# A change to a kernel

A Trainium2 kernel in raw Bass. Each change is traced through the code before it is run; then its result is given, and at the end why.

## The inputs

From the reference program:

~~~python
kernel_name = 'mk_flamingo_gated_d4_seqx_r8_8a6472'
~~~

The reference program's inputs, by name, type and shape:

~~~text
x: float32 [4, 512, 128]
ctx_1024: float32 [4, 77, 128]
mask_BxSxS2_bk0: bool [4, 512, 77]
mask_Bx1x1xS2_bf1: bool [4, 1, 1, 77]
g_xattn: float32 [4]
g_ffn: float32 [4]
L0_xattn_Wq: float32 [128, 128]
L0_xattn_bq: float32 [128]
L0_xattn_Wk: float32 [128, 128]
L0_xattn_bk: float32 [128]
L0_xattn_Wv: float32 [128, 128]
L0_xattn_bv: float32 [128]
L0_xattn_Wo: float32 [128, 128]
L0_xattn_bo: float32 [128]
L0_ffn_router_w: float32 [128, 8]
L0_ffn_router_b: float32 [8]
L0_ffn_expert_w: float32 [8, 128, 128]
L0_ffn_expert_b: float32 [8, 128]
L1_xattn_Wq: float32 [128, 128]
L1_xattn_Wk: float32 [128, 128]
L1_xattn_Wv: float32 [128, 128]
L1_xattn_gq: float32 [128]
L1_xattn_bq: float32 [128]
L1_xattn_gk: float32 [128]
L1_xattn_bk: float32 [128]
L1_xattn_gv: float32 [128]
L1_xattn_bv: float32 [128]
L1_ffn_gate_w: float32 [8, 128]
L1_ffn_wg: float32 [8, 512, 128]
L1_ffn_bg: float32 [8, 512]
L1_ffn_wi: float32 [8, 512, 128]
L1_ffn_bi: float32 [8, 512]
L1_ffn_wo: float32 [8, 128, 512]
L1_ffn_bo: float32 [8, 128]
L2_xattn_Wq: float32 [128, 1024]
L2_xattn_bq: float32 [1024]
L2_xattn_Wk: float32 [128, 1024]
L2_xattn_bk: float32 [1024]
L2_xattn_Wv: float32 [128, 1024]
L2_xattn_bv: float32 [1024]
L2_xattn_Wo: float32 [1024, 128]
L2_xattn_bo: float32 [128]
L2_ffn_g1: float32 [128]
L2_ffn_Wq: float32 [128, 128]
L2_ffn_Wdkv: float32 [128, 64]
L2_ffn_Wuk: float32 [64, 128]
L2_ffn_Wuv: float32 [64, 128]
L2_ffn_Wo: float32 [128, 128]
L2_ffn_g2: float32 [128]
L2_ffn_gate_w: float32 [128, 8]
L2_ffn_w1: float32 [8, 128, 256]
L2_ffn_w2: float32 [8, 256, 128]
L3_xattn_w_q: float32 [128, 128]
L3_xattn_b_q: float32 [128]
L3_xattn_w_k: float32 [128, 128]
L3_xattn_b_k: float32 [128]
L3_xattn_w_v: float32 [128, 128]
L3_xattn_b_v: float32 [128]
L3_xattn_w_o: float32 [128, 128]
L3_xattn_b_o: float32 [128]
L3_ffn_Wp1: float32 [128, 128]
L3_ffn_bp1: float32 [128]
L3_ffn_Wp2: float32 [128, 8]
L3_ffn_bp2: float32 [8]
L3_ffn_W1: float32 [8, 128, 256]
L3_ffn_b1: float32 [8, 256]
L3_ffn_W2: float32 [8, 256, 128]
L3_ffn_b2: float32 [8, 128]
L3_ffn_Wo: float32 [128, 128]
L3_ffn_bo: float32 [128]
~~~

## The kernel

This version passes the check below. Parts that the changes do not touch are left out, as marked.

~~~python
import numpy as np
import concourse.bass as bass
from concourse import mybir
from contextlib import ExitStack
F32 = mybir.dt.float32
BF16 = mybir.dt.bfloat16
F16 = mybir.dt.float16
I32 = mybir.dt.int32
U8 = mybir.dt.uint8
ALU = mybir.AluOpType
ACT = mybir.ActivationFunctionType
AX = mybir.AxisListType
B, S, D = 4, 512, 128
KEYS = 77
H, HD = 16, 8
HD2 = 64
P = 128
TB = S // P
NT = B * TB
HK = H * KEYS
RG = 4
GK = H // RG * KEYS
CK = B * KEYS
NC = -(-HK // P)
# ... lines 25 to 32 left out
PIECES = 3
BANK = 512
NEG = -3.0e38
SEL = HID2 + J2 + J2 * D + 1
# ... lines 37 to 49 left out
X0, F0, X1, F1, X2, MLA, MOE, X3, F3 = range(9)
KV1 = 2
ROUNDS = {X0: 1, F0: 1, X1: 2, F1: 1, X2: 1, MLA: 2, MOE: 1, X3: 1, F3: 1}
TURNED = {X0: 1, F0: 1, X1: 2, F1: 1, X2: 1, MLA: 1, MOE: 0, X3: 1, F3: 1}
def before(table, s, kv):
    return sum(B * table[i] for i in range(s)) + (kv if s > X1 else 0)
ROUND0 = {s: before(ROUNDS, s, KV1) + (KV1 if s == X1 else 0) for s in range(9)}
TURN0 = {s: before(TURNED, s, 1) + (1 if s == X1 else 0) + (B - 1 if s == X0 else 0) for s in range(9)}
X_NEW = {X0: NT, F0: NT, X1: NT, F1: 2 * B, X2: NT, MLA: B, MOE: NT * E, X3: NT, F3: B}
XNEW0 = {s: 2 + sum(X_NEW[i] for i in range(s)) for s in range(10)}
# ... lines 60 to 69 stand in the diff
BY_DVE = FOLDS // 3
EARLY = 3
HALVES = 2 * B
AHEAD = 2
# ... lines 74 to 76 left out
UNITS, QUADS, WAYS = 2 * B, 4 * B, 4
# ... lines 78 to 80 left out
HOLD = 4
# ... lines 82 to 85 left out
PART = ((0, 116), (116, 115), (231, KEYS))
HELD = ((0, 0), (0, 1), (1, 1), (1, 2), (2, 3))
# ... lines 88 to 92 left out
    for name, every, offset, first, count in (("keys", 16, -20, 1, B), ("queries", 16, -18, 1, B), ("values", 16, -6, 0, B),
                                              ("turn", 4, -3, 0, QUADS), ("out", 8, 15, 0, UNITS),
                                              ("mix", 16, 24, 0, B), ("write", 16, 27, 0, B),
                                              ("rows", 16, 35, 0, 2), ("rows", 16, 32, 2, 3), ("rows", 16, 35, 3, B),
                                              ("route", 16, 38, 0, 2), ("route", 16, 44, 2, 3), ("route", 16, 38, 3, B)):
# ... lines 98 to 109 left out
class Tile:
    def __init__(self, g, u, k):
        self.k = k
        self.n = k if g is None else g * u + k
        self.group = k // TB if g is None else (g + k // TB if u == TB else None)
    def slot(self, m):
        return self.k % m
def skewed_loop(eng, steps, total, unroll):
# ... lines 118 to 139 left out
GROUPS = {
# ... lines 141 to 161 left out
def build(nc, x_in, packed, w_ffn1, w_moe, w_mla, split2, w_ffn3, rope, mask1, mask3, normed1, sums1, out):
    ctx = ExitStack()
    with ctx:
        def sb(name, shape, dt=F32):
            return ctx.enter_context(nc.sbuf_tensor(name, shape, dt))
        def sem(name):
            return ctx.enter_context(nc.semaphore(name))
        W = sb("W", [P, PACKED])
        def w(name, rows=P):
            a, n = PLACE[name]
            return W[0:rows, a:a + n]
        x = sb("x", [P, NT, D])
        FT = sb("FT", [P, B * S])
# ... lines 175 to 177 left out
        qs = sb("qs", [P, 2, P])
        KBD = sb("KBD", [P, B, HK])
        KBG = KBD[:, :, :].rearrange("p b n -> p (b n)")[:, 0:B * GK].rearrange("p (b n) -> p b n", b=B)
        VW = sb("VW", [P, B, NC, D])
        VBD = sb("VBD", [P, HK])
        att = sb("att", [P, 4, HK])
        PT = sb("PT", [P, 2, NC, P])
        C = sb("C", [P, B * HK])
# ... lines 186 to 190 left out
        tg = sb("tg", [P, 8])
# ... lines 192 to 199 left out
        mx = sb("mx", [P, 2, H])
        rs = sb("rs", [P, 2, H])
        ri = sb("ri", [P, 2, H])
        rec = sb("rec", [P, TB, RG, 2])
        w_all = sb("w_all", [P, NT, E])
        hp_s = sb("hp_s", [P, B])
# ... lines 206 to 211 left out
        G = att[:, :, :].rearrange("p a n -> p (a n)")[:, 0:12 * NT * E].rearrange("p (k t e) -> p k t e", k=12, e=E)
# ... lines 213 to 233 left out
        kv_rows = [KBD_flat[0:KEYS, 2100 + r * TB * D:2100 + (r + 1) * TB * D].rearrange("p (t d) -> p t d", d=D)
                   for r in range(KV1)]
# ... lines 236 to 262 left out
        mneg = C[:, 0:NT * KEYS].rearrange("p (t k) -> p t k", k=KEYS)
        rope_a, rope_b = PT[:, 0, 4:8, :].rearrange("p c n -> p (c n)"), PT[:, 1, 0:4, :].rearrange("p c n -> p (c n)")
        VH = VW_flat[:, 0:B * 3 * P].rearrange("p (b j g r) -> p b j g r", b=B, j=3, r=32)
        OH = VW_flat[:, 1536:1536 + B * 3 * 32].rearrange("p (b j r) -> p b j r", b=B, j=3)
        bias_h = VW_flat[:, 1920:2048]
        taken_h = VW_flat[:, 2048:2048 + 2 * P].rearrange("p (a n) -> p a n", a=2)
        weighed_h = VW_flat[:, 2304:2304 + 2 * P].rearrange("p (a n) -> p a n", a=2)
        over_sum = VW_flat[:, 2560:2560 + P]
        PH = PT_flat[:, 0:3 * RG * P].rearrange("p (c n) -> p c n", n=P)
# ... lines 272 to 282 left out
        keys, queries = (a.bitcast(BF16).rearrange("p (r g n) -> p r g n", r=HOLD, g=WAYS) for a in stack_at)
# ... lines 284 to 306 left out
        ps = ctx.enter_context(nc.psum_tensor("ps", [P, 8, BANK], F32))
        flat = ps[:, :, :].rearrange("p b n -> p (b n)")
        ld = {g: sem(f"loaded_{g}") for g in list(GROUPS) + ["f1", "moe", "f3", "rope"]}
        consts = sem("consts")
        values_in = sem("values_in")
        tanh_done = sem("tanh_done")
        bf_done = sem("bf_done")
        s_stats, s_aggr, s_ve, s_rstd, s_xn = map(sem, ("stats_done", "aggregated", "var_eps", "rstd_done", "normed"))
        turned, turned_sb = sem("turned"), sem("turned_copied")
        x_new = sem("x_new")
# ... lines 317 to 325 left out
        kbd, vbd, vw_ps, vw_sb, vw_bo = map(sem, ("kbd_done", "vbd_done", "vw_ps", "vw_sb", "vw_bo"))
        fold_ps, fold_act, fold_dve = sem("fold_ps"), sem("fold_act"), sem("fold_dve")
        ctx_sb = sem("ctx_projected")
        staged, scores, scores_read, rowmax, shifted = map(sem, ("q_staged", "scores", "scores_read", "rowmax", "shifted"))
        expd, rowsum, recip, probs, probsT_ps, probsT, attn_out = map(
            sem, ("exp_done", "rowsum", "recip", "probs", "probsT_ps", "probsT", "attn_out"))
        mla_ps, mla_sb, zeros_set, ones_set, mask_set = map(sem, ("mla_ps", "mla_sb", "zeros_set", "ones_set", "mask_set"))
# ... lines 333 to 355 left out
        cross_ps, cross_taken, x_biased = map(sem, ("cross_ps", "cross_taken", "x_biased"))
# ... lines 357 to 360 left out
        def tiles_before(s):
            return LAYER[s] * NT
        def wait(eng, sm, value):
            if isinstance(value, int) and value <= 0:
                return
            eng.wait_ge(sm, value)
# ... lines 367 to 370 left out
        def cols(b, n=S):
            return bass.ds(b * n, n)
        def batch(t, b):
            v = t[:, bass.ds(b, 1)]
            return v.rearrange("p b n -> p (b n)") if len(v.shape) == 3 else v.rearrange("p b c n -> p (b c n)")
        def heads(a):
            return a.rearrange("p (h k) -> p h k", k=KEYS)
        def by_group(a):
            return a.rearrange("p (g h k) -> p g h k", g=RG, k=KEYS)
        def group_scores(s):
            if s == X2:
                return heads(flat[:, 0:HK])
            return ps[:, 0:RG, 0:GK].rearrange("p g (h k) -> p g h k", k=KEYS)
        def over_group_keys(a):
            return a.rearrange("p (g h) -> p g h", g=RG).unsqueeze(3).to_broadcast([P, RG, H // RG, KEYS])
        SPLIT = H - 6
        def over_keys(a):
            return a.unsqueeze(2).to_broadcast([P, H, KEYS])
        def over_part(a):
            return a.unsqueeze(2).to_broadcast([P, SPLIT, KEYS])
# ... lines 391 to 411 left out
        block = ctx.enter_context(nc.Block())
        @block.sync
        def _(sp):
# ... lines 415 to 426 left out
            for g in "bcde":
                a, z = WIDTH[g]
                load(W[:, a:z], packed[:, a:z], g)
                if g == "b":
                    load(mask_u8[:, :].rearrange("p (t k) -> p t k", k=KEYS),
                         mask1.bitcast(U8).rearrange("(t p k) -> p t k", p=P, k=KEYS), "b")
# ... lines 433 to 443 stand in the diff
                sp.wait_ge(sent[r], 16 * len(range(r, SLOTS, SENT)))
            for b in range(B):
                for a in range(K2):
                    rows = bass.ds(a * NT * P + b * S, S)
                    sp.dma_start(back[a][:, b * TB:(b + 1) * TB, :],
                                 sums1[rows, :].rearrange("(t p) d -> p t d", p=P)).then_inc(rows_in[b], 16)
            sp.wait_ge(x_new, XNEW0[X2])
# ... lines 451 to 456 left out
            def stack(side, n):
                b, c = divmod(n, 4)
                sp.wait_ge((k_spilled, q_spilled)[side], 16 * (b + 1))
                for i in range(PIECES):
                    for j in range(PIECES):
                        at = HD * (PIECES * i + j)
                        src = split2[side, b, (i, j)[side], 32 * c:32 * c + 32, :].rearrange("(d g) n -> d g n", g=WAYS)
# ... lines 464 to 486 left out
        def _(pe):
            mm = pe.matmul
            ident = w("ident")
# ... lines 490 to 494 left out
            def turn(nth, rounds, s=None, b=0, bank=7):
# ... lines 496 to 500 left out
                for i in range(TB):
                    src = xn1[:, b * TB + i, 0:D] if s in (F0, F1) else y[:, b * TB + i, :] if s == F3 else xn_at[nth % 2][:, i, :]
# ... lines 503 to 538 left out
            def keys_values(s, part=None):
# ... lines 540 to 556 left out
                else:
# ... lines 558 to 571 left out
                    for b in range(B):
                        if b >= 2:
                            pe.wait_ge(fold_act, FOLDS - BY_DVE + b - 1)
                        for c in range(NC):
                            m = P if c < NC - 1 else LAST
                            k = 3 * (b % 2) + c // 4
                            t = pe.transpose(ps[0:m, k, (c % 4) * D:(c % 4 + 1) * D], VWT[:, b, c * P:c * P + m],
                                             ident)
                        t.then_inc(fold_ps, 1)
# ... lines 581 to 587 stand in the diff
                        for c in range(3):
                            a, z = c * BANK, min((c + 1) * BANK, HK)
                            m = mm(flat[:, a:z], qs[:, t.slot(2), :], batch(KBD, t.group)[:, a:z],
# ... lines 591 to 593 left out
                    else:
                        for g in range(RG):
                            rows = slice(32 * g, 32 * g + 32)
                            m = mm(ps[:, g, 0:GK], qs[rows, t.slot(2), :], batch(KBG, t.group)[rows, :],
                                   start=True, stop=True)
# ... lines 599 to 606 stand in the diff
                            m = P if c < NC - 1 else LAST
# ... lines 608 to 619 stand in the diff
                        for c in range(4 * k, min(4 * k + 4, NC)):
                            m = P if c < NC - 1 else LAST
                            q = mm(attended(s, t), PT[0:m, t.slot(2), c, :],
                                   batch(VW, t.group)[0:m, c * D:(c + 1) * D], start=(c == 0), stop=(c == NC - 1))
                    q.then_inc(attn_out, 1)
                if s != X2:
                    pe.wait_ge(kbd, KEYED[s] + 1)
# ... lines 627 to 633 stand in the diff
                        t = mm(ps[0:m, banks[j], b * P:(b + 1) * P], ctx3[:, b, :, :].rearrange("p i k -> p (i k)")[:, a % 231:a % 231 + m],
                               w(f"{LAYER[s]}wv"), start=True, stop=True)
# ... lines 636 to 647 left out
            def headwise(s, wo):
                n0, m0 = tiles_before(s), HEADS0[s]
                def score(t):
                    pe.wait_ge(shifted, n0 + t + 1)
                    if s == X3 and t % TB == 0:
                        pe.wait_ge(roped, t // TB + 1)
                    if s == X0 and t == 0:
                        pe.wait_ge(q_sb, B)
                    if s == X0 and t >= TB and t % 2 == 0:
                        pe.wait_ge(side_sb, side_query(t // 2) + 1)
                    for g in range(RG):
                        rows = slice(32 * g, 32 * g + 32)
                        m = mm(ps[:, g, 0:GK], FT[rows, t * P:(t + 1) * P], KBG[rows, t // TB, :], start=True, stop=True)
                    m.then_inc(scores, 1)
# ... lines 662 to 664 left out
                def turn_exp(t, parts):
                    pe.wait_ge(expd, n0 + t + 3)
                    for j in parts:
                        a, m = PART[j]
                        pe.wait_ge(probsT, 3 * (n0 + t) + j + 1)
                        if s == X0 and j == 2 and 1 <= t <= 2 * (HALVES - 4):
                            pe.wait_ge(side_sb, t + 4)
                        for g in range(RG):
                            q = pe.transpose(ps[0:m, 4 + j, g * P:(g + 1) * P],
                                             att[:, 2 + t % 2, g * GK + a:g * GK + a + m], ident)
                        q.then_inc(probsT_ps, 1)
                def weigh(t):
                    wait(pe, cross_taken, m0 + t)
                    for j, (a, m) in enumerate(PART):
                        pe.wait_ge(probsT, 3 * (n0 + t) + j + 4)
                        for g in range(RG):
                            mm(ps[32 * g:32 * g + 32, 7, 0:P], VH[0:m, t // TB, j, g, :], PH[0:m, RG * j + g, :],
                               start=(j == 0), stop=False)
                        for g in range(RG):
                            q = mm(ps[32 * g:32 * g + 32, 7, P:2 * P], OH[0:m, t // TB, j, :], PH[0:m, RG * j + g, :],
                                   start=False, stop=(j == 2))
                    q.then_inc(attn_out, 1)
# ... lines 687 to 909 left out
            def turn_q1(b):
                pe.wait_ge(s_xn, TB * (ROUND0[X1] + 2 * (b + 1)))
                pe.wait_ge(turned_sb, TURN0[X1] + B + b)
# ... lines 913 to 918 stand in the diff
            turn_x(2)
            pe.wait_ge(e0_scaled, NT)
            pe.wait_ge(e0_added, NT)
            q1(1)
            turn_x(3)
            q1(2)
# ... lines 925 to 931 stand in the diff
            keys_values(X2)
            prepare(X2, None)
            cross(X2)
            pe.wait_ge(ld["d"], 16)
            def latents(b):
                turned_copied(MLA, b)
                wait(pe, mla_sb, b)
                mm(ps[0:LAT, 6, :], w("mwd"), FT[:, cols(b)], start=True, stop=True).then_inc(mla_ps, 1)
                if b == 0:
                    pe.wait_ge(ld["moe"], 32)
                    mm(ps[:, 4, :], w_q, FT[:, cols(0)], start=True, stop=True).then_inc(first_ps, 1)
# ... lines 943 to 987 left out
            def score(step, way):
                n, g = divmod(step, WAYS)
                t, i = WAYS * step + way, TB - 1 - way
                if g == 0 and way == 0:
                    pe.wait_ge(stacked[n % HOLD], 16 * 2 * PIECES * PIECES * (n // HOLD + 1))
                wait(pe, qk_max, t - RINGS + 1)
                mm(ps[:, 2 * (t % RINGS), 0:(i + 1) * P], queries[0:STACK, n % HOLD, g, i * P:(i + 1) * P],
                   keys[0:STACK, n % HOLD, g, 0:(i + 1) * P], start=True, stop=True).then_inc(qk_ps, 1)
# ... lines 996 to 1069 left out
            def out3(t):
                pe.wait_ge(r3_sb, t.n + 1)
                pe.wait_ge(x_new, t.n + XNEW0[F3])
# ... lines 1073 to 1076 left out
        @block.scalar
        def _(act):
            go = act.activation
# ... lines 1080 to 1085 stand in the diff
                    if bias is not None:
                        t = go(dst, ps[:, turn_bank(s, b), :], ACT.Identity, scale=scale, bias=bias)
                    elif scale is not None:
# ... lines 1089 to 1091 left out
                t.then_inc(turned_sb, 1)
# ... lines 1093 to 1122 left out
            def cross(s, scale):
                n0 = tiles_before(s)
# ... lines 1125 to 1148 stand in the diff
                def evacuate(t):
                    act.wait_ge(attn_out, t.n + n0 + 1)
                    for k in range(3):
                        act.wait_ge(probsT_ps, t.n * 3 + 3 * n0 + k + 7)
                        if k < 2:
                            go(PT[:, t.slot(2), 4 * k:4 * k + 4, :].rearrange("p c n -> p (c n)"), ps[:, k0 + k, :],
                               ACT.Copy).then_inc(probsT, 1)
# ... lines 1156 to 1171 stand in the diff
                (j, i), m = HELD[n], PART[HELD[n][0]][1]
                mine = slice(i * HD, (i + 1) * HD)
                act.wait_ge(vw_ps, j + 1 + (0 if s == X0 else 3))
                go(VH[0:m, :, j, :, mine], ps[0:m, V_BANK[s][j], :].rearrange("p (b g r) -> p b g r", b=B, g=RG)[:, :, :, mine],
                   ACT.Copy, scale=w("hk", m)[:, n:n + 1]).then_inc(vw_sb, 1)
            def head_values(n):
# ... lines 1178 to 1185 left out
                m, mine = PART[j][1], slice(i * HD, (i + 1) * HD)
# ... lines 1187 to 1196 left out
            def headwise(s, scale):
                n0, m0 = tiles_before(s), HEADS0[s]
                def exponent(t):
                    act.wait_ge(shifted, n0 + t + 2)
                    act.wait_ge(probsT_ps, 3 * (n0 + t) + 3)
                    go(att[:, 2 + t % 2, :], att[:, t % 2, :], ACT.Exp, scale=scale).then_inc(expd, 1)
                def take(t):
                    act.wait_ge(cross_ps, m0 + t + 1)
                    if t >= 2:
                        act.wait_ge(x_new, XNEW0[s] + t - 1)
                    go(taken_h[:, t % 2, :], ps[:, 7, 2 * P:3 * P], ACT.Copy, scale=tg[:, LAYER[s]:LAYER[s] + 1])\
                        .then_inc(cross_taken, 1)
                def copy_turned(t, parts):
                    act.wait_ge(attn_out, n0 + t + 2)
                    for j in parts:
                        a, m = PART[j]
                        act.wait_ge(probsT_ps, 3 * (n0 + t) + j + 7)
                        go(PH[0:m, RG * j:RG * (j + 1), :].rearrange("p c n -> p (c n)"), ps[0:m, 4 + j, :], ACT.Copy)\
                            .then_inc(probsT, 1)
# ... lines 1216 to 1266 left out
            def routed():
# ... lines 1268 to 1272 left out
                def swish(j):
# ... lines 1274 to 1276 left out
                    for c in range(J1):
# ... lines 1278 to 1280 left out
                        go(sg1[:, k, c * P:(c + 1) * P], ps[:, 2 + 2 * k, c * P:(c + 1) * P], ACT.Silu,
                           bias=chosen1[:, k, at:at + 1]).then_inc(silu1, 1)
                def weigh(j):
                    act.wait_ge(out_ps, j + 1)
                    act.wait_ge(weight_set, j + 1)
                    if j >= SENT:
                        act.wait_ge(sent[j % SENT], 16 * (j // SENT))
                    go(result[:, j % SENT, :], ps[:, 6 + j % 2, 0:D], ACT.Copy, scale=weight[:, j % RING:j % RING + 1])\
                        .then_inc(out_sb, 1)
# ... lines 1290 to 1299 left out
            def normed_half(h):
                if h == 2:
                    act.wait_ge(offset_set, 2)
                for i in range(2):
                    k = 2 * h + i
                    go(xn_s[:, 2 * (h % 2) + i, :], x[:, k, :], ACT.Identity, scale=rstd[:, k:k + 1],
                       bias=offset[:, k:k + 1]).then_inc(s_xn, 1)
# ... lines 1307 to 1321 left out
            go(FT[:, cols(0)], ps[:, 7, :], ACT.Identity, bias=w("0b")[:, 0:1]).then_inc(q_sb, 1)
            normed_half(2)
            normed_half(3)
            headwise(X0, HD ** -0.5)
# ... lines 1326 to 1332 stand in the diff
                wait(act, e0_pair, t - 1)
                wait(act, e0_half, t - 1)
                for e in range(HALF):
                    m = go(wide[:, t % 2, e, :], ps[:, 6 * (t % 2) + e // 4, e % 4 * D:(e % 4 + 1) * D], ACT.Copy,
                           scale=w_all[:, t, e:e + 1])
                m.then_inc(e0_scaled, 1)
            def context1():
                act.wait_ge(turned, TURN0[X1] + 1)
                go(kT_s, ps[:, 4, 0:CK], ACT.Identity, scale=w("1gb")[:, 2:3], bias=w("1gb")[:, 3:4])\
                    .then_inc(turned_sb, 1)
# ... lines 1343 to 1350 left out
            def turned_x(b):
                act.wait_ge(turned, TURN0[X1] + b + 2)
                if b >= 2:
                    act.wait_ge(q_ps, B + b - 1)
# ... lines 1355 to 1362 stand in the diff
                act.wait_ge(turned, nth)
                for i in range(TB):
                    k = b * TB + i
                    go(xn_at[nth % 2][:, i, :], ps[:, Q1_BANK[b], i * D:(i + 1) * D], ACT.Identity,
                       scale=rstd[:, k:k + 1], bias=offset[:, k:k + 1]).then_inc(s_xn, 2)
            for b in range(B):
# ... lines 1369 to 1384 stand in the diff
                turned_copy(F1, b, 0, [(FT[:, cols(b)], None, None)])
            def take_projected(us):
                for u in us:
                    c = u // 2
                    act.wait_ge(kv_ps, KV_PS0[X2] + u + 1)
                    go((kT2, vT2)[u % 2][c], ps[:, u % 6, 0:CK], ACT.Identity,
                       bias=w("2b")[:, 8 + 8 * (u % 2) + c:9 + 8 * (u % 2) + c]).then_inc(ctx_sb, 1)
            act.wait_ge(ld["c"], 16)
# ... lines 1393 to 1452 left out
            def exponent(step, j):
                n, g = divmod(step, WAYS)
                t = WAYS * step + j
                if g == 0 and j == 0:
                    wait(act, pv_ps, n - 1)
                act.wait_ge(kq_ps, t + 1)
                go(probabilities(n, g)[:, j * S:j * S + S - j * P], ps[:, 2 * (t % RINGS) + 1, 0:S - j * P], ACT.Exp)\
                    .then_inc(kq_exp, 1)
# ... lines 1461 to 1496 left out
            def result3(t):
                act.wait_ge(r3_ps, t.n + 1)
                wait(act, o3_ps, t.n)
                go(r_s[:, :, :].rearrange("p i d -> p (i d)"), ps[:, 2, :], ACT.Identity,
                   bias=sel[:, t.slot(2), SEL - 1:SEL]).then_inc(r3_sb, 1)
            skewed_loop(act, [(result3, 1), (gelu3, 0)], B, 2)
        @block.gpsimd
        def _(pool):
# ... lines 1505 to 1509 left out
            def root(n, b, var=ve, out=rstd, rounds=1):
                pool.wait_ge(s_ve, n + 1)
                at = slice(b * TB, (b + 1) * TB)
                tt(out[:, at], var[:, at], minus_half[:, :], ALU.pow).then_inc(s_rstd, rounds)
# ... lines 1514 to 1518 left out
            def roots(s, k=0):
                for b in range(B):
                    root(ROUND0[s] + k * B + b, b)
            def cross(s):
                n0 = tiles_before(s)
                def normalize(t):
                    pool.wait_ge(recip, t.n + n0 + 1)
# ... lines 1526 to 1531 stand in the diff
                    pool.wait_ge(kv_sb, KV_SB0[X3])
# ... lines 1533 to 1535 left out
                def add_bias(t):
                    if s == X0:
# ... lines 1538 to 1544 stand in the diff
                    if k < NT:
                        add_bias(k)
# ... lines 1547 to 1550 left out
            pool.wait_ge(ld["a"], 16)
# ... lines 1552 to 1570 left out
            def sum0(t):
# ... lines 1572 to 1575 left out
                if t >= 2:
                    pool.wait_ge(x_new, XNEW0[F0] + t - 1)
# ... lines 1578 to 1584 left out
            for t in range(NT):
                sum0(t)
# ... lines 1587 to 1594 stand in the diff
                if j >= RING:
                    pool.wait_ge(got_ps, j - RING + 1)
                    pool.wait_ge(weight_set, j - RING + 1)
                pool.indirect_dma_start(picked[:, j % RING, :], None, normed1,
                                        bass.IndirectOffsetOnAxis(src_row[:, j:j + 1], 0)).then_inc(got[j % RING], 16)
# ... lines 1600 to 1633 left out
            def split(side, b, ops):
                rest, pieces, chain, flat_set = ((k_rest, k_pieces, k_chain, k_flat), (q_rest, q_pieces, q_chain, q_flat))[side]
                done, spilled = ((k_split, k_spilled), (q_split, q_spilled))[side]
                for op in ops:
# ... lines 1638 to 1645 left out
                    else:
                        tt(pieces[:, 2, :], rest, pieces[:, 1, :], ALU.subtract).then_inc(done, 1)
# ... lines 1648 to 1653 left out
            for r in range(1, HOLD):
                fill(r)
# ... lines 1656 to 1662 stand in the diff
                    a = m * 3 * VE + HD
                    pool.memset(ones[:, :, a:a + 1], 1.0).then_inc(ones_set, 1)
            def split_max(n):
# ... lines 1666 to 1669 left out
                by_head = nm_pieces[:, n % 2, :, 0:PIECES * WAYS].rearrange("p i (g k) -> p g i k", k=PIECES)
# ... lines 1671 to 1723 left out
        def _(dve):
# ... lines 1725 to 1758 left out
            def rows_of(t, b):
                return lambda i: t[:, b * TB + i, :]
# ... lines 1761 to 1763 left out
            def normed_rows(s, b):
                normed(ROUND0[s] + b, None, rows_of(x, b), lambda i: xn1[:, b * TB + i, 0:D], b)
# ... lines 1766 to 1778 left out
            def block_keys(s):
# ... lines 1780 to 1787 left out
                t.then_inc(kbd, 1)
# ... lines 1789 to 1792 left out
            def cross(s):
                n0 = tiles_before(s)
# ... lines 1795 to 1836 stand in the diff
                    if isinstance(t.n, int) and 0 <= t.n - (NT - TB) < EARLY:
                        b = t.n - (NT - TB)
                        dve.wait_ge(x_new, XNEW0[s] + (b + 1) * TB)
                        moments(ROUND0[s + 1] + b, rows_of(x, b), b)
                        if s in (X0, X1) and b == EARLY - 1:
                            for n in range(AHEAD):
                                normed_rows(s + 1, n)
                def update(t):
                    dve.wait_ge(attn_out, t.n + n0 + 3)
# ... lines 1846 to 1857 stand in the diff
                def largest(t):
                    dve.wait_ge(scores, n0 + t + 3)
                    v.tensor_reduce(mx[:, t % 2, :].rearrange("p (g h) -> p g h", g=RG), group_scores(s), AX.X, ALU.max)\
                        .then_inc(rowmax, 1)
                def shift(t):
                    dve.wait_ge(rowmax, n0 + t + 1)
                    dve.wait_ge(expd, n0 + t + 1)
                    tt(by_group(att[:, t % 2, :]), group_scores(s), over_group_keys(mx[:, t % 2, :]), ALU.subtract)\
                        .then_inc(shifted, 1)
                def divide(t):
                    dve.wait_ge(attn_out, n0 + t + 3)
                    wait(dve, cross_ps, m0 + t - 1)
                    v.reciprocal(over_sum, ps[:, 7, P:2 * P]).then_inc(recip, 1)
                    dve.wait_ge(recip, n0 + t + 1)
                    tt(weighed_h[:, t % 2, :], ps[:, 7, 0:P], over_sum, ALU.mult).then_inc(probs, 1)
                for k in range(NT + 2):
# ... lines 1874 to 1883 left out
                    if k >= TB * B - B + 2 and k - (NT - TB + 2) < EARLY:
                        b = k - (NT - TB + 2)
                        dve.wait_ge(x_new, XNEW0[s] + (b + 1) * TB)
                        moments(ROUND0[s + 1] + b, rows_of(x, b), b)
# ... lines 1888 to 1893 stand in the diff
                one = lambda k: G[:, 3, :, k:k + 1]
                wide_ = lambda a: a.to_broadcast([P, NT, E])
                desc = w("desc").unsqueeze(1).to_broadcast([P, NT, E])
# ... lines 1897 to 2164 left out
            v.tensor_copy(identb[:, :], w("ident")).then_inc(bf_done, 1)
# ... lines 2166 to 2202 left out
            for t in range(NT + 1):
# ... lines 2204 to 2212 left out
                if 2 <= t < 2 + B:
# ... lines 2214 to 2216 left out
                    dve.wait_ge(x_new, XNEW0[F0] + t)
# ... lines 2218 to 2220 left out
            def moments_of_q1(b):
                dve.wait_ge(q_ps, B + b + 1)
                moments(n0 + 2 * b + 1, lambda i: ps[:, Q1_BANK[b], i * D:(i + 1) * D], b, of_rows=n0 + 2 * b + 1)
            for b in range(B):
                moments_of_q1(b)
# ... lines 2226 to 2232 stand in the diff
            dispatch()
            routed()
            dve.wait_ge(ld["c"], 16)
# ... lines 2236 to 2238 left out
            for b in range(B):
                dve.wait_ge(x_new, XNEW0[F1] + B + b + 1)
# ... lines 2241 to 2272 left out
            def largest(step, way):
                n, g = divmod(step, WAYS)
                t, i = WAYS * step + way, TB - 1 - way
                if g == 0 and way == 0:
                    wait(dve, nm_split, n - 1)
                dve.wait_ge(qk_ps, t + 1)
                wait(dve, qk_max, t - 1)
                z = (i + 1) * P
                v.tensor_tensor_reduce(unused[t % 2][:, 0:z], ps[:, 2 * (t % RINGS), 0:z], visible[:, S - z:S], -1.0, -NEG,
                                       ALU.add, ALU.min, nm[:, n % 2, g, i:i + 1]).then_inc(qk_max, 1)
# ... lines 2283 to 2378 left out
    ident = np.eye(P, dtype=f)
# ... lines 2380 to 2431 left out
    at = np.array([HD * h + r // WAYS % HD for r, h in enumerate(head_of)])
# ... lines 2433 to 2444 left out
def kernel(**inputs):
# ... lines 2446 to 2478 left out
    split2 = nc.dram_tensor("split2", (2, B, PIECES, P, S), BF16, kind="Internal").ap()
# ... lines 2480 to 2483 left out
~~~

## The check

Each version is built for the chip and then run in the instruction-level simulator with its race detector on. The run must end, and the outputs must be finite and agree with the reference within bounds. A version can fail by a data race, a semaphore race, a deadlock, NaN or inf, wrong values, a read of memory that it has not written, or a refusal by the build. The simulator fills memory that was never written with NaN and refuses most reads of bytes that still belong to an earlier tile.

## Change 1, to the kernel above

~~~diff
--- before.py
+++ after.py
@@ -60,10 +60,8 @@
 LAYER = {X0: 0, X1: 1, X2: 2, X3: 3}
 KV_PS0 = {X0: 0, X1: 1, X2: 2, X3: 2 + H}
 KV_SB0 = {X0: 0, X3: 2}
-HEADS0 = {X0: 0, X3: NT}
+HEADS0 = {X0: 0, X1: NT, X3: 2 * NT}
 KEYED = {X0: 0, X1: 1, X3: 2}
-SHARES = [(h, r, min(KEYS, r + P - (h * KEYS + r) % P)) for h in range(H)
-          for r in (0, P - h * KEYS % P) if r < KEYS]
 E0_LINKS = NT * (HALF - 1)
 WARM = {MLA: 8, F3: 6}
 FOLDS = 3 * H
@@ -433,11 +431,14 @@
                     load(U[:, :], w_ffn1, "f1")
             load(mask3_u8[:, :], mask3, "e")
             sp.wait_ge(kv_chain, 2)
-            sp.wait_ge(zeros_set, B)
-            for h, a, z in SHARES:
-                at = h * KEYS + a
-                block = slice(h * HD, (h + 1) * HD)
-                sp.dma_start(VW[at % P:at % P + z - a, :, at // P, block], kv_rows[1][a:z, :, block]).then_inc(values_in, 16)
+            sp.wait_ge(x_new, XNEW0[F0])
+            for j, i in HELD:
+                (first, rows), mine = PART[j], slice(i * HD, (i + 1) * HD)
+                a, z = max(first, i * KEYS), min(first + rows, (i + 1) * KEYS)
+                for g in range(RG):
+                    sp.dma_start(VH[a - first:z - first, :, j, g, mine],
+                                 kv_rows[1][a - i * KEYS:z - i * KEYS, :, 32 * g + i * HD:32 * g + (i + 1) * HD])\
+                        .then_inc(values_in, 16)
             sp.wait_ge(rows_set, 2)
             sp.dma_start(normed1.rearrange("(t p) d -> p t d", p=P), xn1[:, :, :]).then_inc(xn_out, 16)
             for r in range(SENT):
@@ -581,7 +582,7 @@
             def cross(s):
                 n0 = tiles_before(s)
                 def score(t):
-                    pe.wait_ge(staged, t.n + n0 - NT + 1)
+                    pe.wait_ge(staged, t.n + 1)
                     pe.wait_ge(scores_read, t.n + n0 - NT + 1)
                     causal = s == X2 and t.k % TB == 0
                     if s == X2:
@@ -599,8 +600,6 @@
                     m.then_inc(scores, 1)
                 def turn_probs(t):
                     pe.wait_ge(probs, t.n + n0 + 3)
-                    if s == X1 and t.n == 0:
-                        pe.wait_ge(turned_sb, TURN0[X1] + 2 * B + 1)
                     for k in range(3):
                         pe.wait_ge(probsT, t.n * 3 + 3 * n0 + k + 1)
                         for c in range(4 * k, min(4 * k + 4, NC)):
@@ -608,12 +607,7 @@
                             q = pe.transpose(ps[0:m, (3 if s == X2 else 4) + k, (c % 4) * P:(c % 4 + 1) * P],
                                              att[:, 2 + t.slot(2), c * P:c * P + m], ident)
                         q.then_inc(probsT_ps, 1)
-                def late_fold(t):
-                    if s == X1 and t.n + 2 < B:
-                        turn_q1(t.n + 2)
                 def product(t):
-                    if s == X1 and t.n == 0:
-                        pe.wait_ge(values_in, 16 * len(SHARES))
                     pe.wait_ge(x_new, t.n + XNEW0[s] - (1 if s == X2 else 0))
                     for k in range(3):
                         pe.wait_ge(probsT, t.n * 3 + 3 * n0 + k + 4)
@@ -627,7 +621,7 @@
                 if s == X2:
                     pe.wait_ge(vw_bo, 1)
                     pe.wait_ge(bf_done, 2)
-                skewed_loop(pe, [(score, 0), (late_fold, 0), (product, 3), (turn_probs, 2)], NT, TB if s == X2 else NT)
+                skewed_loop(pe, [(score, 0), (product, 3), (turn_probs, 2)], NT, TB if s == X2 else NT)
             def head_values(s, banks):
                 for j, (a, m) in enumerate(PART):
                     for b in range(B):
@@ -913,6 +907,58 @@
                 for i in range(TB):
                     t = pe.transpose(ps[:, 5 - b % 2, i * P:(i + 1) * P], xn_at[(TURN0[X1] + B + b) % 2][:, i, :], ident)
                 t.then_inc(turned, 1)
+            def second_cross():
+                n0, m0 = tiles_before(X1), HEADS0[X1]
+                def score(t):
+                    pe.wait_ge(scores_read, t + 1)
+                    if t % TB == 0:
+                        pe.wait_ge(turned_sb, TURN0[X1] + B + t // TB + 2)
+                    for g in range(RG):
+                        rows = slice(32 * g, 32 * g + 32)
+                        m = mm(ps[:, g, 0:GK], FT[rows, t * P:(t + 1) * P], KBG[rows, t // TB, :], start=True, stop=True)
+                    m.then_inc(scores, 1)
+                def turn_exp(t, parts):
+                    pe.wait_ge(expd, n0 + t + 3)
+                    for j in parts:
+                        a, m = PART[j]
+                        pe.wait_ge(probsT, 3 * (n0 + t) + j + 1)
+                        for g in range(RG):
+                            q = pe.transpose(ps[0:m, 4 + j, g * P:(g + 1) * P],
+                                             att[:, t % 4, g * GK + a:g * GK + a + m], ident)
+                        q.then_inc(probsT_ps, 1)
+                def turn_back(t):
+                    pe.wait_ge(cross_taken, m0 + t + 1)
+                    for k in range(2):
+                        q = pe.transpose(ps[:, 7, (2 + k) * P:(3 + k) * P], taken_h[:, k, :], ident)
+                    q.then_inc(cross_ps, 1)
+                def weigh(t):
+                    pe.wait_ge(probs, n0 + t + 2)
+                    for j, (a, m) in enumerate(PART):
+                        pe.wait_ge(probsT, 3 * (n0 + t) + j + 4)
+                        for g in range(RG):
+                            mm(ps[32 * g:32 * g + 32, 7, 0:P], VH[0:m, t // TB, j, g, :], PH[0:m, RG * j + g, :],
+                               start=(j == 0), stop=False)
+                        for g in range(RG):
+                            q = mm(ps[32 * g:32 * g + 32, 7, P:2 * P], OH[0:m, t // TB, j, :], PH[0:m, RG * j + g, :],
+                                   start=False, stop=(j == 2))
+                    q.then_inc(attn_out, 1)
+                pe.wait_ge(kbd, KEYED[X1] + 1)
+                for k in range(NT + 4):
+                    if k < NT:
+                        score(k)
+                    if k + 2 < B:
+                        turn_q1(k + 2)
+                    if k == 3:
+                        pe.wait_ge(turned_sb, TURN0[X1] + 2 * B + 1)
+                    if 0 <= k - 3 < NT:
+                        turn_exp(k - 3, (0,))
+                    if 0 <= k - 4 < NT:
+                        turn_back(k - 4)
+                    if 0 <= k - 3 < NT:
+                        turn_exp(k - 3, (1, 2))
+                        if k == 3:
+                            pe.wait_ge(values_in, 16 * RG * len(HELD))
+                        weigh(k - 3)
             turn_x(0)
             turn_x(1)
             q1(0)
@@ -925,7 +971,7 @@
             q1(3)
             turn_q1(0)
             turn_q1(1)
-            cross(X1)
+            second_cross()
             prepare(F1, lambda b: route(F1, b, w("1gw")))
             dispatch()
             routed()
@@ -1080,6 +1126,8 @@
             ident = w("ident")
             act.wait_ge(ld["a"], 16)
             go(tg[:, :], w("gates"), ACT.Tanh).then_inc(tanh_done, 1)
+            act.wait_ge(ld["k"], 16)
+            go(hp_s[:, 0:2], w("1gb")[:, 0:2], ACT.Copy, scale=HD ** -0.5).then_inc(tanh_done, 1)
             def turned_copy(s, b, k, copies):
                 act.wait_ge(turned, TURN0[s] + k * B + b + 2)
                 for dst, scale, bias in copies:
@@ -1125,24 +1173,8 @@
                 k0 = 3 if s == X2 else 4
                 def stage(t):
                     act.wait_ge(scores, t.n + n0 + 1)
-                    q = FT[:, bass.ds(t.n * P, P)]
-                    if s == X1:
-                        go(qs[:, t.slot(2), :], q, ACT.Copy, scale=HD ** -0.5).then_inc(staged, 1)
-                    else:
-                        go(qs[:, t.slot(2), :], q, ACT.Copy).then_inc(staged, 1)
+                    go(qs[:, t.slot(2), :], FT[:, bass.ds(t.n * P, P)], ACT.Copy).then_inc(staged, 1)
                 def exponent(t):
-                    if s == X1:
-                        act.wait_ge(rowmax, t.n + n0 + 1)
-                        act.wait_ge(probsT_ps, t.n * 3 + 3 * n0 + 3)
-                        wait(act, recip, t.n + n0 - 1)
-                        for h in range(SPLIT, H):
-                            keys = slice(h * KEYS, (h + 1) * KEYS)
-                            go(att[:, 2 + t.slot(2), keys], att[:, t.slot(2), keys], ACT.Exp,
-                               bias=mx[:, t.slot(2), h:h + 1], accum_out=rs[:, t.slot(2), h:h + 1])
-                        act.wait_ge(shifted, t.n + n0 + 2)
-                        go(att[:, 2 + t.slot(2), 0:SPLIT * KEYS], att[:, t.slot(2), 0:SPLIT * KEYS], ACT.Exp)\
-                            .then_inc(expd, 1)
-                        return
                     act.wait_ge(shifted, t.n + n0 + 2)
                     act.wait_ge(probsT_ps, t.n * 3 + 3 * n0 + 3)
                     go(att[:, 2 + t.slot(2), :], att[:, t.slot(2), :], ACT.Exp, scale=scale).then_inc(expd, 1)
@@ -1156,16 +1188,6 @@
                         else:
                             go(PT[:, t.slot(2), 8, :], ps[:, k0 + 2, 0:P], ACT.Copy)
                             go(PT[0:LAST, t.slot(2), 9, :], ps[0:LAST, k0 + 2, P:2 * P], ACT.Copy).then_inc(probsT, 1)
-                def last_queries(t):
-                    if isinstance(t.n, int) and t.n == 1:
-                        queries1(B - 1)
-                        act.wait_ge(turned_sb, TURN0[X1] + 2 * B + 1)
-                if s == X1:
-                    def stage_next(t):
-                        if not isinstance(t.n, int) or t.n >= 2:
-                            stage(t)
-                    steps = [(stage_next, -1), (evacuate, 3), (exponent, 1), (last_queries, 0)]
-                    return stage, lambda: skewed_loop(act, steps, NT, TB)
                 skewed_loop(act, [(stage, 0), (evacuate, 3), (exponent, 1)], NT, TB)
             def first_values(s, n):
                 act.wait_ge(vbd, 1 if s == X0 else 4)
@@ -1326,7 +1348,6 @@
             starts(act, F0)
             for b in range(B):
                 turned_copy(F0, b, 0, [(FT[:, cols(b)], None, None)])
-                go(VW[:, b, :, :], ident.unsqueeze(1).to_broadcast([P, NC, D]), ACT.Copy, scale=0.0).then_inc(zeros_set, 1)
             gate_exp(0, 3, G[:, 1, :, :], G[:, 2, :, :])
             def scale0(t):
                 act.wait_ge(e0_ps, t + 1)
@@ -1355,8 +1376,9 @@
                 go(xT_at[b % 2], ps[:, 5 - b % 2, :], ACT.Copy).then_inc(turned_sb, 1)
             def queries1(b):
                 act.wait_ge(turned, TURN0[X1] + B + b + 2)
-                go(FT[:, cols(b)], ps[:, 5 - b % 2, :], ACT.Identity, scale=w("1gb")[:, 0:1],
-                   bias=w("1gb")[:, 1:2]).then_inc(turned_sb, 1)
+                act.wait_ge(tanh_done, 2)
+                go(FT[:, cols(b)], ps[:, 5 - b % 2, :], ACT.Identity, scale=hp_s[:, 0:1],
+                   bias=hp_s[:, 1:2]).then_inc(turned_sb, 1)
             def normed_q1(b):
                 nth = TURN0[X1] + B + b
                 act.wait_ge(offset_set, 2 * b + 4)
@@ -1369,16 +1391,35 @@
                 turned_x(b)
             normed_q1(0)
             queries1(0)
-            act.wait_ge(turned_sb, TURN0[X1] + B + 2)
-            stage1, second_cross = cross(X1, 1.0)
-            stage1(Tile(None, TB, 0))
-            stage1(Tile(None, TB, 1))
             normed_q1(1)
             queries1(1)
             normed_q1(2)
             queries1(2)
             normed_q1(3)
-            act.wait_ge(turned_sb, TURN0[X1] + B + 4)
+            def second_cross():
+                n0, m0 = tiles_before(X1), HEADS0[X1]
+                def exponent(t):
+                    act.wait_ge(shifted, n0 + t + 2)
+                    go(att[:, t % 4, :], att[:, t % 4, :], ACT.Exp).then_inc(expd, 1)
+                def take(t):
+                    act.wait_ge(attn_out, n0 + t + 3)
+                    act.wait_ge(cross_ps, m0 + t)
+                    go(taken_h[:, :, :].rearrange("p a n -> p (a n)"), ps[:, 7, 0:2 * P], ACT.Copy).then_inc(cross_taken, 1)
+                def copy_turned(t):
+                    act.wait_ge(attn_out, n0 + t + 2)
+                    for j, (a, m) in enumerate(PART):
+                        act.wait_ge(probsT_ps, 3 * (n0 + t) + j + 7)
+                        go(PH[0:m, RG * j:RG * (j + 1), :].rearrange("p c n -> p (c n)"), ps[0:m, 4 + j, :], ACT.Copy)\
+                            .then_inc(probsT, 1)
+                for k in range(NT + 4):
+                    if 0 <= k - 4 < NT:
+                        take(k - 4)
+                    if 0 <= k - 2 < NT:
+                        exponent(k - 2)
+                    if k == 1:
+                        queries1(B - 1)
+                    if 0 <= k - 3 < NT:
+                        copy_turned(k - 3)
             second_cross()
             starts(act, F1)
             for b in range(B):
@@ -1526,6 +1567,22 @@
                     p = heads(att[:, 2 + t.slot(2), :])
                     tt(p, p, over_keys(ri[:, t.slot(2), :]), ALU.mult).then_inc(probs, 1)
                 skewed_loop(pool, [(normalize, 0)], NT, TB)
+            def second_cross():
+                n0 = tiles_before(X1)
+                def shift(t):
+                    pool.wait_ge(rowmax, n0 + t + 1)
+                    a = heads(att[:, t % 4, :])
+                    tt(a, a, over_keys(mx[:, t % 2, :]), ALU.subtract).then_inc(shifted, 1)
+                def update(t):
+                    pool.wait_ge(probs, n0 + t + 3)
+                    tt(x[:, t, :], x[:, t, :], weighed_h[:, t % 2, :], ALU.add).then_inc(x_new, 1)
+                for k in range(NT + 6):
+                    if 0 <= k - 1 < NT:
+                        shift(k - 1)
+                    if 0 <= k - 5 < NT:
+                        update(k - 5)
+                    if 0 <= k - NT - 1 < EARLY:
+                        root(ROUND0[F1] + k - NT - 1, k - NT - 1)
             def headwise(s):
                 m0 = HEADS0[s]
                 if s == X0:
@@ -1538,7 +1595,7 @@
                         pool.wait_ge(s_xn, max(TB, 2 * (t // 2) + 2))
                     tt(x[:, t, :], x[:, t, :], bias_h, ALU.add).then_inc(x_biased, 1)
                 def update(t):
-                    pool.wait_ge(x_biased, m0 + t + 1)
+                    pool.wait_ge(x_biased, t + 1 + (NT if s == X3 else 0))
                     pool.wait_ge(cross_taken, m0 + t + 1)
                     tt(x[:, t, :], x[:, t, :], taken_h[:, t % 2, :], ALU.add).then_inc(x_new, 1)
                 for k in range(NT + 1):
@@ -1587,8 +1644,8 @@
             for b in range(B):
                 root(ROUND0[X1] + 2 * b + 1, b, rounds=2)
                 set_offset(b + 1, slice(b * TB, (b + 1) * TB), ROUND0[X1] + 2 * (b + 1))
-            cross(X1)
-            roots(F1)
+            second_cross()
+            root(ROUND0[F1] + B - 1, B - 1)
             pool.wait_ge(plan_chain, PLANS)
             pool.wait_ge(xn_out, 16)
             def pick(j):
@@ -1656,7 +1713,7 @@
             for held in held_at:
                 pool.memset(held, 0.0).then_inc(zeros_set, 1)
             pool.memset(nm_pieces, 0.0).then_inc(zeros_set, 1)
-            pool.wait_ge(zeros_set, B + 3)
+            pool.wait_ge(zeros_set, 3)
             for held in held_at:
                 for m in range(2):
                     ones = held[:, 0:TB * VROW].rearrange("p (r k) -> p r k", k=4 * VE)
@@ -1795,42 +1852,21 @@
                 def add_to_scores(t):
                     dve.wait_ge(scores, t.n + n0 + 3)
                     dve.wait_ge(expd, t.n + n0 + 1)
-                    if s == X1:
-                        m = mneg[:, bass.ds(t.n, 1), :].to_broadcast([P, H, KEYS])
-                        m = m.rearrange("p (g h) k -> p g h k", g=RG)
-                        tt(by_group(att[:, t.slot(2), :]), group_scores(s), m, ALU.add).then_inc(scores_read, 1)
-                    else:
-                        tt(att[:, t.slot(2), :], flat[:, 0:HK], batch(C[:, :].rearrange("p (b n) -> p b n", b=B), t.group),
-                           ALU.add).then_inc(scores_read, 1)
+                    tt(att[:, t.slot(2), :], flat[:, 0:HK], batch(C[:, :].rearrange("p (b n) -> p b n", b=B), t.group),
+                       ALU.add).then_inc(scores_read, 1)
                 def largest(t):
-                    if s in (X1, X2):
-                        src = heads(att[:, t.slot(2), :])
-                        dve.wait_ge(scores_read, t.n + n0 - NT + 2)
-                    else:
-                        src = group_scores(s)
-                        dve.wait_ge(scores, t.n + n0 + 3)
-                        dve.wait_ge(expd, t.n + n0 + 1)
-                    top = mx[:, t.slot(2), :]
-                    if s not in (X1, X2):
-                        top = top.rearrange("p (g h) -> p g h", g=RG)
-                    v.tensor_reduce(top, src, AX.X, ALU.max, negate=s == X1).then_inc(rowmax, 1)
+                    dve.wait_ge(scores_read, t.n + n0 - NT + 2)
+                    v.tensor_reduce(mx[:, t.slot(2), :], heads(att[:, t.slot(2), :]), AX.X, ALU.max).then_inc(rowmax, 1)
                 def shift(t):
                     a = heads(att[:, t.slot(2), :])
                     dve.wait_ge(rowmax, t.n + n0 + 1)
-                    if s == X1:
-                        tt(a[:, 0:SPLIT, :], a[:, 0:SPLIT, :], over_part(mx[:, t.slot(2), 0:SPLIT]), ALU.add).then_inc(shifted, 1)
-                    elif s == X2:
-                        tt(a, a, over_keys(mx[:, t.slot(2), :]), ALU.subtract).then_inc(shifted, 1)
-                    else:
-                        tt(by_group(att[:, t.slot(2), :]), group_scores(s), over_group_keys(mx[:, t.slot(2), :]),
-                           ALU.subtract).then_inc(shifted, 1)
+                    tt(a, a, over_keys(mx[:, t.slot(2), :]), ALU.subtract).then_inc(shifted, 1)
                 def total(t):
                     dve.wait_ge(expd, t.n + n0 + 3)
-                    n = SPLIT if s == X1 else H
-                    v.tensor_reduce(rs[:, t.slot(2), 0:n], heads(att[:, 2 + t.slot(2), :])[:, 0:n, :], AX.X, ALU.add)\
+                    v.tensor_reduce(rs[:, t.slot(2), :], heads(att[:, 2 + t.slot(2), :]), AX.X, ALU.add)\
                         .then_inc(rowsum, 1)
                 def invert(t):
-                    dve.wait_ge(rowsum, t.n + n0 - NT + 1)
+                    dve.wait_ge(rowsum, t.n + 1)
                     dve.wait_ge(probs, t.n + n0 + 1)
                     v.reciprocal(ri[:, t.slot(2), :], rs[:, t.slot(2), :]).then_inc(recip, 1)
                 def early_moments(t):
@@ -1846,12 +1882,7 @@
                     xt = x[:, bass.ds(t.n, 1), :].rearrange("p t d -> p (t d)")
                     stt(xt, attended(s, t), tg[:, LAYER[s]:LAYER[s] + 1], xt, ALU.mult, ALU.add)\
                         .then_inc(x_new, 1)
-                if s == X1:
-                    steps = [(add_to_scores, 0), (largest, 0), (total, 1), (invert, 1), (shift, 0)]
-                elif s == X2:
-                    steps = [(add_to_scores, 0), (total, 1), (largest, 0), (invert, 1), (shift, 0)]
-                else:
-                    steps = [(largest, 0), (shift, 0), (total, 1), (invert, 1)]
+                steps = [(add_to_scores, 0), (total, 1), (largest, 0), (invert, 1), (shift, 0)]
                 skewed_loop(dve, steps + [(update, 3), (early_moments, 3)], NT, TB)
             def headwise(s):
                 n0, m0 = tiles_before(s), HEADS0[s]
@@ -1888,6 +1919,40 @@
                         if s == X0 and b == EARLY - 1:
                             for n in range(AHEAD):
                                 normed_rows(s + 1, n)
+            def second_cross():
+                n0, m0 = tiles_before(X1), HEADS0[X1]
+                def add_mask(t):
+                    dve.wait_ge(scores, n0 + t + 3)
+                    dve.wait_ge(probsT_ps, 3 * (n0 + t - 3) + 6)
+                    m = mneg[:, t:t + 1, :].to_broadcast([P, H, KEYS]).rearrange("p (g h) k -> p g h k", g=RG)
+                    tt(by_group(att[:, t % 4, :]), group_scores(X1), m, ALU.add).then_inc(scores_read, 1)
+                def largest(t):
+                    dve.wait_ge(scores_read, t + 2)
+                    dve.wait_ge(shifted, n0 + t)
+                    v.tensor_reduce(mx[:, t % 2, :], heads(att[:, t % 4, :]), AX.X, ALU.max).then_inc(rowmax, 1)
+                def divide(t):
+                    dve.wait_ge(cross_ps, m0 + t + 1)
+                    if t >= 2:
+                        dve.wait_ge(x_new, XNEW0[X1] + t - 1)
+                    by_head = lambda a: a.rearrange("p (h d) -> p h d", d=HD)
+                    v.reciprocal(ri[:, t % 2, :].unsqueeze(2), by_head(ps[:, 7, 3 * P:4 * P])[:, :, 0:1]).then_inc(recip, 1)
+                    dve.wait_ge(recip, n0 + t + 1)
+                    stt(by_head(weighed_h[:, t % 2, :]), by_head(ps[:, 7, 2 * P:3 * P]), tg[:, 1:2],
+                        ri[:, t % 2, :].unsqueeze(2).to_broadcast([P, H, HD]), ALU.mult, ALU.mult).then_inc(probs, 1)
+                for k in range(NT + 4):
+                    if k < NT:
+                        add_mask(k)
+                    if 0 <= k - 4 < NT:
+                        divide(k - 4)
+                    if k < NT:
+                        largest(k)
+                    if 0 <= k - NT < EARLY:
+                        b = k - NT
+                        dve.wait_ge(x_new, XNEW0[X1] + (b + 1) * TB)
+                        moments(ROUND0[F1] + b, rows_of(x, b), b)
+                        if b == EARLY - 1:
+                            for n in range(AHEAD):
+                                normed_rows(F1, n)
             def gate(s, n, base, tanh):
                 c = Chain(dve, gate_chain, base)
                 g = lambda k: G[:, k, :, :]
@@ -2226,7 +2291,7 @@
                 if b + 1 < B:
                     moments(n0 + 2 * (b + 1), rows_of(x, b + 1), b + 1)
             dve.wait_ge(tables_set, 1)
-            cross(X1)
+            second_cross()
             starts(dve, F1)
             norm_x(F1, EARLY)
             gate(F1, 1, TOP1, tg[:, 5:6])
~~~

### Trace

1. Hunks in order.
- Constants: `HEADS0` gains X1 at NT=16, X3 moves to 32; `SHARES` goes.
- Sync: the `zeros_set` wait becomes `x_new >= XNEW0[F0]`; 5 x 4 = 20 DMAs into `VH`, `values_in`.
- PE `cross`: the `staged` base drops, X1 branches go.
- PE `second_cross`: banks 0-3, 4-6, 7; `FT`, `KBG`, `att`, `taken_h`, `VH`, `OH`, `PH`; turn_q1 inside.
- ACT: `hp_s`, a second `tanh_done`; X1 staging and the VW zeroing removed; new exponent/take/copy loop.
- Pool: in-place shift, update, three early roots; the X3 `x_biased` base; `zeros_set` 3.
- DVE: `cross` is X2 only; `rowsum` wait `t.n + 1`; new mask/largest/divide loop.

2. Counters after X0 (n0=16, m0=16). The waits in kept code imply priming of 2 for `scores`, `expd`, `attn_out`, `probs`; 1 for `shifted`, `scores_read`; 3 for `probsT`; 6 for `probsT_ps`; 0 for `recip`, `cross_ps`, `cross_taken`. In the new loops each tile gives one of each of the former group, three of each transpose counter, and one `cross_ps` and one `cross_taken`. X3 with m0=32 therefore matches. `x_biased` gets 16 in X0 and none in X1, so X3's `t + 1 + 16` matches. `staged` and `rowsum` now count only X2, so `t.n+1` is right. `scores_read` still gets 16 in X1, so X2's base of NT stands.

3. Does removing the four VW zeroings starve a wait? Pool waits `zeros_set, 3` after two `held_at` memsets and `nm_pieces`: three increments, matching. Any other waits on it would be in omitted lines.

4. Is `VH` right without zeroing? X0 writes each HELD block over all m rows, scaled by column n of `hk`, which masks rows of other heads. Row ranges of the DMAs: (0,0) 0..77; (0,1) 77..116; (1,1) 116..154, local 0..38; (1,2) 154..231, local 38..115; (2,3) 231..308, local 0..77. They tile 308 keys exactly. Feature columns 32g+8i match head 4g+i and the `KBG` row groups. Source and destination are both [rows, 4, 8]. Untouched places keep X0's zeros, and `OH` keeps its ones because the only printed writer in between, the zeroing, is removed.

5. Can the DMA overtake X0's readers? `x_new` at XNEW0[F0] covers update(15), which follows `cross_taken`, `cross_ps`, divide and `attn_out`, so every X0 weigh is finished. PE waits for 16*4*5=320 = 20 DMAs x 16 before weigh(0): the full count, as the Trainium skill's DMA page requires.

6. Query scale. ACT writes `hp_s` = (scale, bias)*8^-0.5 and queries1 waits `tanh_done` 2. Both increments come from ACT, a strict FIFO, so waits for 1 still mean the tanh. Identity(scale'*x+bias') equals the earlier scaled copy. Whether `1gb` lies in group k stands in omitted GROUPS.

7. Entry into PSUM. PE passes turn_q1(1) before score(0), as before, so normed_q1(0) and (1) have read their banks. score(0) waits `turned_sb` at TURN0+4+2: context 1, turned_x 4, queries1(0) 1. This is 6, matching. turn_q1(2) and turn_q1(3) use banks 5 and 4 at k=0,1; turn_exp touches 4-6 and weigh 7 only after `TURN0+2B+1` = 9, which is queries1(3). ACT runs queries1(3) at its k=1, before exponent(0), so no cycle forms.

8. First trips. PE k=3: score(3), turn_exp(0), weigh(0). ACT k=2 exponent(0), k=3 exponent(1) then copy_turned(0). DVE add_mask(0..3) wait at most `probsT_ps` 3*16+6=54, already reached. k=4: score(4); turn_exp(1,0) needs exponent(1), done at ACT k=3; turn_back(0) needs take(0), first at ACT k=4 and needing weigh(0); weigh(1) needs divide(0), which follows add_mask(4), needing score(4) and turn_exp(0). All earlier. Pool k=5 runs shift(4), update(0).

9. Middle trip t=8. add_mask(8) writes `att[0]` after `probsT_ps` 3*21+6=69: tiles through 4 fully turned. largest(8) needs `shifted` 24 = 1+16+7, shifts 0..6, protecting `mx[0]`. exponent(8) needs shift(8). divide(8) needs updates 0..6, protecting `weighed_h[0]` and `ri[0]`. update(6) is at pool k=11, needing divide(6) at DVE k=10; divide(8) is at k=12. Pool's shift(10) before it needs largest(10), at DVE k=10. This progresses.

10. Bank 7, the sharing point. weigh(t) waits `probs` n0+t+2, hence divides through t-1. take(t) waits weigh(t) and `cross_ps` m0+t, so turn_back(t-1) has finished reading `taken_h`. turn_back(t) waits take(t); divide(t) waits turn_back(t). PE, ACT and DVE thus alternate on bank 7. Banks 4-6 alternate through `probsT`, banks 0-3 through `scores_read`.

11. `has_written`. weigh starts j=0 with start=True on columns 0:P for each quadrant, clearing the bank's bits there; the sum matmuls with start=False then overwrite at j=0 and accumulate for j=1,2. turn_back lies between groups, never inside one, so the clearing described on the Trainium skill's PSUM page harms no open group.

12. Arithmetic and operands. taken_h k=0 holds values, k=1 sums; their transposes land at 2P and 3P. The reciprocal reads [P,16,1] in and out. stt has one PSUM tensor input, one SBUF broadcast and one SBUF scalar. Pool touches only `att`, `mx`, `x`, `weighed_h`, all SBUF. Masked entries at about -1e9 minus the maximum stay finite.

13. Slots. Is a new early write into `att[2]` or `att[3]` dangerous? add_mask(2) waits score(2), which PE issues after turn_q1(3); PE matmuls complete in program order, so earlier PE reads are over. `G` covers `att` 0..1535 (with E=8), slots 0 and 1, as before.

14. Last trips. turn_back(15), take(15) and divide(15) are k=19, inside NT+4; update(15) is k=20, inside NT+6. Moments b=0,1,2 at DVE k=16,17,18 need updates 3, 7, 11; update(11) is pool k=16, after divide(11) at DVE k=15. Roots at pool k=17,18,19 follow, then the fourth: four roots, as `roots(F1)` gave. normed_rows(F1,0) and (F1,1) at DVE k=18 need roots 0 and 1 only: pool reaches k=18 with update(13), whose divide was at DVE k=17.

15. Could F1's first turn enter bank 7 during divide(15)? normed_rows(F1,0) precedes divide(15), so `s_xn` alone would not guard it. The guard and `turn_bank` for F1 are in omitted lines; the former update(15) sat in the same position after the early normed rows, and `x_new` also covers divide(15). No printed line shows a collision.

16. Weighing. No printed count, bank or slot fails. The riskiest new access is the three-engine use of bank 7, closed by `pe.wait_ge(probs, n0 + t + 2)` together with the `cross_taken` and `cross_ps` waits. Remaining doubt lies in omitted items: the group of `1gb`, other uses of `hp_s`, and the F1 turn guard. The forecast is a pass.

Verdict before the run: it passes the check (chance of passing: 79 in 100).

### Result

The version passed the check. It also gave the right result on a Trainium2 chip.

## Why change 1 passed

A near version deadlocked:

~~~text
DeadlockException: Deadlock detected!
simulate(): machine quiescent with 6 timeline(s) still parked — deadlock:
  Core 0: PL waits for an instruction of its own.
  The program has branches, so an instruction said to be still to come may never run.
  Core 0: PL is stuck at I-11390 (EventSemaphore, just before kernel.py:1600): x_biased (Sem250) is 18 and must be >= 33. PL I-11392 (TensorTensor, kernel.py:1596) would add 1, but comes 2 instructions after this wait, on the same engine; 13 more instructions would add to it.
[cut]
~~~

From that version to this one:

~~~diff
--- before.py
+++ after.py
@@ -1596,5 +1596,5 @@
                     tt(x[:, t, :], x[:, t, :], bias_h, ALU.add).then_inc(x_biased, 1)
                 def update(t):
-                    pool.wait_ge(x_biased, m0 + t + 1)
+                    pool.wait_ge(x_biased, t + 1 + (NT if s == X3 else 0))
                     pool.wait_ge(cross_taken, m0 + t + 1)
                     tt(x[:, t, :], x[:, t, :], taken_h[:, t % 2, :], ALU.add).then_inc(x_new, 1)
~~~

X0 and X3 share the `headwise` code, and X1 now stands between them in some counters. `HEADS0 = {X0: 0, X1: NT, X3: 2 * NT}` moves X3's base from 16 to 32. That suits `cross_ps` and `cross_taken`, which `second_cross` raises once per tile, but `x_biased` is raised only by `add_bias`, in X0 and X3.

The line that keeps this right is `pool.wait_ge(x_biased, t + 1 + (NT if s == X3 else 0))`. At X3's first update it asks for 17: 16 increments from X0 and one from X3.

The near version had `m0 + t + 1`, which is 33 there. Its message agrees: `x_biased` is 18, which is X0's 16 plus two, and "must be >= 33". One further increment stands behind the wait on the same Pool queue and 13 more would follow, so the total is 18 + 1 + 13 = 32. Even all of them would never reach 33. Pool waits for itself and the other engines park behind it.

The deciding rule is from the code, and the message confirms it: a wait's base must fit the increments that earlier layers really make, together with any priming. Before the change, 16 was the right base for all three counters. This version passed the simulator and gave the right result on the chip.

The trace in hindsight. The forecast was right. Step 2 decided it: `x_biased` "gets 16 in X0 and none in X1, so X3's `t + 1 + 16` matches", the very wait that hung the near version.

Step 12 is false in "Pool touches only `att`, `mx`, `x`, `weighed_h`": `second_cross` on Pool also calls `root` three times, which reads `var` and `minus_half` and writes `rstd`. Step 4 is false in "the only printed writer in between, the zeroing": the old `SHARES` DMAs also wrote into `VW`, some of them into the columns of `OH`. They are removed too, so `OH` still stands.

Steps 3, 4, 6, 13 and 15 rest partly on left-out lines: the number of `held_at` buffers, the values of `hk` and the first zeros of `VH`, the load group of `1gb`, the value of E, and F1's turn guard. Step 7 leaves `Q1_BANK` unexamined. The result shows that none of these broke the tested run; it does not show which line guards each.

To carry over. When a new layer is added to a shared table of semaphore bases, recount for every wait that uses the table whether the new layer raises that semaphore; one it does not raise needs its own base.
